# Extra TensorE work in the pipelined edge-group step of a GNN message-passing kernel

A Trainium2 kernel in raw Bass, reviewed for correctness before it was run.

## The reference

~~~python
import numpy as np
import jax
import jax.numpy as jnp
def _softmax(x, axis=-1):
    return jax.nn.softmax(x, axis=axis)
def _gelu(x):
    return jax.nn.gelu(x, approximate=True)
def _silu(x):
    return jax.nn.silu(x)
def _sigmoid(x):
    return jax.nn.sigmoid(x)
def _layernorm(x, axis=-1, eps=1e-05):
    m = jnp.mean(x, axis=axis, keepdims=True)
    v = jnp.var(x, axis=axis, keepdims=True)
    return (x - m) / jnp.sqrt(v + eps)
def _scatter_add(tgt, idx, src, axis=0):
    return tgt.at[idx].add(src)
def _segment_sum(src, seg, n):
    return jax.ops.segment_sum(src, seg, n)
kernel_name = 'mk_gnn_preln_d1_gnn_r8_6d69e6'
def setup_inputs(seed: int=0):
    np.random.seed(seed)
    _w = jnp.asarray
    def _rec_inputs():
        import jax
        import jax.numpy as jnp
        _gk = jax.random.key(seed)
        x = -0.0005121 + 1.001 * jax.random.normal(jax.random.fold_in(_gk, 1), (6250, 64), jnp.float32)
        src = jax.random.randint(jax.random.fold_in(_gk, 2), (200000,), 0, 6250, jnp.int32)
        dst = jnp.minimum((6250 * jax.random.uniform(jax.random.fold_in(_gk, 3), (200000,)) ** 2.0).astype(jnp.int32), 49999)
        _o = jnp.argsort(dst, stable=True)
        src = src[_o]
        dst = dst[_o]
        edge_attr_8 = -4.12889e-05 + 1 * jax.random.normal(jax.random.fold_in(_gk, 12), (200000, 8), jnp.float32)
        return (x, src, dst, edge_attr_8)
    x, src, dst, edge_attr_8 = _rec_inputs()
    def _L0_gnn_setup():
        import jax, jax.numpy as jnp
        import numpy as np
        N_NODES = 6250
        N_EDGES = 100000
        D = 64
        N_BASIS = 8
        key = jax.random.key(seed)
        ks = jax.random.split(key, 16)
        inp = {'p': jax.random.normal(ks[0], (N_NODES, D), dtype=jnp.float32), 'idx_i': jax.random.randint(ks[1], (N_EDGES,), 0, N_NODES), 'idx_j': jax.random.randint(ks[2], (N_EDGES,), 0, N_NODES), 'basis': jax.random.normal(ks[3], (N_EDGES, N_BASIS), dtype=jnp.float32), 'pp_W1': jax.random.normal(ks[4], (D, D), dtype=jnp.float32) / np.sqrt(D), 'pp_b1': jnp.zeros((D,), dtype=jnp.float32), 'pp_W2': jax.random.normal(ks[5], (D, D), dtype=jnp.float32) / np.sqrt(D), 'pp_b2': jnp.zeros((D,), dtype=jnp.float32), 'pi_W1': jax.random.normal(ks[6], (2 * D, D), dtype=jnp.float32) / np.sqrt(2 * D), 'pi_b1': jnp.zeros((D,), dtype=jnp.float32), 'pi_W2': jax.random.normal(ks[7], (D, D), dtype=jnp.float32) / np.sqrt(D), 'pi_b2': jnp.zeros((D,), dtype=jnp.float32), 'pi_W3': jax.random.normal(ks[8], (D, D * N_BASIS), dtype=jnp.float32) / np.sqrt(D), 'ii_W1': jax.random.normal(ks[9], (D, D), dtype=jnp.float32) / np.sqrt(D), 'ii_b1': jnp.zeros((D,), dtype=jnp.float32), 'ii_W2': jax.random.normal(ks[10], (D, D), dtype=jnp.float32) / np.sqrt(D), 'ii_b2': jnp.zeros((D,), dtype=jnp.float32)}
        return inp
    _L0_gnn_all = _L0_gnn_setup()
    _L0_gnn_in = {k: v for k, v in _L0_gnn_all.items() if k in ('pp_W1', 'pp_b1', 'pp_W2', 'pp_b2', 'pi_W1', 'pi_b1', 'pi_W2', 'pi_b2', 'pi_W3', 'ii_W1', 'ii_b1', 'ii_W2', 'ii_b2')}
    del _L0_gnn_all
    return {'x': x, 'src': src, 'dst': dst, 'edge_attr_8': edge_attr_8, 'L0_gnn_pp_W1': _L0_gnn_in['pp_W1'], 'L0_gnn_pp_b1': _L0_gnn_in['pp_b1'], 'L0_gnn_pp_W2': _L0_gnn_in['pp_W2'], 'L0_gnn_pp_b2': _L0_gnn_in['pp_b2'], 'L0_gnn_pi_W1': _L0_gnn_in['pi_W1'], 'L0_gnn_pi_b1': _L0_gnn_in['pi_b1'], 'L0_gnn_pi_W2': _L0_gnn_in['pi_W2'], 'L0_gnn_pi_b2': _L0_gnn_in['pi_b2'], 'L0_gnn_pi_W3': _L0_gnn_in['pi_W3'], 'L0_gnn_ii_W1': _L0_gnn_in['ii_W1'], 'L0_gnn_ii_b1': _L0_gnn_in['ii_b1'], 'L0_gnn_ii_W2': _L0_gnn_in['ii_W2'], 'L0_gnn_ii_b2': _L0_gnn_in['ii_b2']}
def reference(x, src, dst, edge_attr_8, L0_gnn_pp_W1, L0_gnn_pp_b1, L0_gnn_pp_W2, L0_gnn_pp_b2, L0_gnn_pi_W1, L0_gnn_pi_b1, L0_gnn_pi_W2, L0_gnn_pi_b2, L0_gnn_pi_W3, L0_gnn_ii_W1, L0_gnn_ii_b1, L0_gnn_ii_W2, L0_gnn_ii_b2):
    import jax
    import jax.numpy as jnp
    def _L0_gnn_ref(p, idx_i, idx_j, basis, pp_W1, pp_b1, pp_W2, pp_b2, pi_W1, pi_b1, pi_W2, pi_b2, pi_W3, ii_W1, ii_b1, ii_W2, ii_b2):
        import jax, jax.numpy as jnp
        import numpy as np
        N_NODES = 6250
        N_EDGES = 100000
        D = 64
        N_BASIS = 8
        p1 = jnp.tanh(p @ pp_W1 + pp_b1) @ pp_W2 + pp_b2
        inter = jnp.concatenate([p1[idx_i], p1[idx_j]], axis=-1)
        inter = inter @ pi_W1 + pi_b1
        inter = inter @ pi_W2 + pi_b2
        inter = inter @ pi_W3
        inter = inter.reshape(inter.shape[0], D, N_BASIS)
        i1 = jnp.einsum('ecb,eb->ec', inter, basis)
        i1 = jnp.tanh(i1 @ ii_W1 + ii_b1) @ ii_W2 + ii_b2
        out = jax.ops.segment_sum(i1, idx_j, num_segments=p1.shape[0])
        return out
    h = jnp.maximum(_layernorm(x, axis=-1), 0.0)
    x = x + _L0_gnn_ref(h, src, dst, edge_attr_8, L0_gnn_pp_W1, L0_gnn_pp_b1, L0_gnn_pp_W2, L0_gnn_pp_b2, L0_gnn_pi_W1, L0_gnn_pi_b1, L0_gnn_pi_W2, L0_gnn_pi_b2, L0_gnn_pi_W3, L0_gnn_ii_W1, L0_gnn_ii_b1, L0_gnn_ii_W2, L0_gnn_ii_b2)
    return x
_drawn_inputs = setup_inputs
def setup_inputs(seed=0):
    import zlib
    import numpy as np
    out = dict(_drawn_inputs(seed))
    spreads = {'L0_gnn_pp_b1': (0.0, 0.1),
     'L0_gnn_pp_b2': (0.0, 0.1),
     'L0_gnn_pi_b1': (0.0, 0.1),
     'L0_gnn_pi_b2': (0.0, 0.1),
     'L0_gnn_ii_b1': (0.0, 0.1),
     'L0_gnn_ii_b2': (0.0, 0.1)}
    factors = {}
    for name, (base, spread) in spreads.items():
        noise = np.random.default_rng([zlib.crc32(name.encode()), seed]).standard_normal(out[name].shape)
        drawn = base * np.exp(spread * noise) if base else spread * noise
        out[name] = jnp.asarray(drawn.astype(out[name].dtype))
    for name, factor in factors.items():
        out[name] = (out[name] * factor).astype(out[name].dtype)
    return out
~~~

## The kernel before

This version passed the check below.

Parts that the change does not touch are left out, as marked.

~~~python
from contextlib import ExitStack
import numpy as np
import concourse.bass as bass
from concourse import mybir
def program(nc, x, src, dst, edge_attr, pp_W1, pp_b1, pp_W2, pp_b2, pi_W1, pi_b1, pi_W2, pi_b2, pi_W3,
            ii_W1, ii_b1, ii_W2, ii_b2, out, u_tab, v_tab, loc_tab):
    f32, i32, u32, bf16 = mybir.dt.float32, mybir.dt.int32, mybir.dt.uint32, mybir.dt.bfloat16
    ALU, ACT, AX = mybir.AluOpType, mybir.ActivationFunctionType, mybir.AxisListType
    N, D = x.shape
    E, NB = edge_attr.shape
    P = 128
    EPS = 1e-5
    NPP = 50
    NP = N // NPP
    PAIRS = NPP // 2
    CHUNKS = [(q, min(4, PAIRS - q)) for q in range(0, PAIRS, 4)]
    NC = len(CHUNKS)
    HALF = 24
    X_CUTS = [0, 8, 24, 50]
    ON_ACT = (5, 6)
    SHARES = (slice(0, 112), slice(112, NP))
    TILES = 4
    GE = P * TILES
    FULL = E // GE
    PART = (E - FULL * GE) // TILES
    NG = FULL + 1
    RB = 4
    RQ = -(-NG // RB)
    W = P // 3
    BW = 512
    NBLK = -(-N // BW)
    F = NB * D
    FC = F // P
    NBT = TILES * NB
    QT = P // TILES
    UR = 8
    VR = 4
    HR = 4
    BR = 8
    BT = 4
    PIECE = 16
    PIECES = -(-FULL // PIECE)
    LD = 8
    UN = UR
    LOOP_END = NG // UN * UN
    VPR = 4
# ... lines 47 to 49 left out
    with ctx:
        def sb(name, shape, dt=f32):
            return ctx.enter_context(nc.sbuf_tensor(name, shape, dt))
        def sem(name):
            return ctx.enter_context(nc.semaphore(name))
# ... lines 55 to 64 left out
        ident = sb("ident", [P, P])
        ident_b = sb("ident_b", [P, P], bf16)
        iota_f = sb("iota_f", [P, BW])
        iota_i = sb("iota_i", [P, 2], i32)
        iota_p = sb("iota_p", [P, 3])
        iota_8 = sb("iota_8", [P, 1])
        spread = sb("spread", [P, NB, D], bf16)
        g_sb = sb("g_sb", [P, FC, D])
        w_out = sb("w_out", [D + 1, D])
# ... lines 74 to 124 left out
        spread_ps = ctx.enter_context(nc.psum_tensor("spread_ps", [P, TILES, FC * P], f32))
        bank = [spread_ps[:, i, :] for i in range(TILES)] + [
            ctx.enter_context(nc.psum_tensor(f"bank{i}", [P, 512], f32))[:, :] for i in range(TILES, 8)]
        s_ps = [bank[4][:, 0:2 * P], bank[5][:, 0:2 * P]]
        z_ps, t_ps = bank[6][:, 0:2 * P], bank[6][:, 2 * P:2 * P + TILES * D]
        seg_ps = bank[7][0:D + 1, 0:W]
# ... lines 131 to 217 left out
        V_STORES = [32 * len(range(i, NC, VPR)) for i in range(VPR)]
        N_WEIGHTS = 8
        STEPS = range(NG + 5)
# ... lines 221 to 327 left out
        def _(pool):
# ... lines 329 to 340 left out
            nc.gpsimd.iota(iota_f[:], pattern=[[1, BW]], base=0, channel_multiplier=0,
                           allow_small_or_imprecise_dtypes=True)
            nc.gpsimd.memset(b_parts[:], 0.0)
            nc.gpsimd.memset(t_sb[:], 1.0)
# ... lines 345 to 383 left out
        def _(act):
# ... lines 385 to 484 left out
            def copy_st(r):
                tiles = st_sb[:, r, :].rearrange("p (a q j e) -> p j q a e", a=TILES, q=2, j=2)
                for j in range(2):
                    part = slice(j * D, (j + 1) * D)
                    for h in range(2):
                        last = nc.scalar.activation(tiles[h * D:(h + 1) * D, j], s_ps[r][part].rearrange(
                            "p (q a e) -> p q a e", q=2, a=TILES), ACT.Identity, bias=s_bias[part, 0:1])
                return last
# ... lines 493 to 519 left out
        def _(dve):
# ... lines 521 to 574 left out
            dve.wait_ge(consts, 1)
            nc.vector.tensor_copy(ident_b[:], ident[:])
            nc.vector.tensor_copy(iota_p[:, 0:1], iota_i[:, 0:1])
            nc.vector.tensor_scalar(iota_i[:, 1:2], iota_i[:, 0:1], NB - 1, None, ALU.bitwise_and)
# ... lines 579 to 605 left out
            dve.wait_ge(consts, 2)
            nc.vector.tensor_scalar(spread[:], iota_f[:, 0:NB].unsqueeze(2).to_broadcast([P, NB, D]),
                                    iota_8[:, 0:1], None, ALU.is_equal).then_inc(made, 1)
            u_copy(4)
# ... lines 610 to 784 left out
                        dve.drain()
                        nc.vector.tensor_scalar(dhot[:], dhot[:], -float(BW), None, ALU.add)
                        dve.wait_ge(g_seg, g * NBLK + blk + 2)
                        block_sums = acc_all[0:D + 1, bass.ds(blk * BW, BW)]
                        nc.vector.tensor_tensor(block_sums, block_sums, blk_ps, ALU.add)
                        dve.drain()
            dve.drain().then_inc(acc_ready, 1)
            for c in range(7):
                n = min(8, NPP - 8 * c) * D
                dve.wait_ge(y_ps, c + 1)
                nc.vector.tensor_tensor(x_sb[:, c * 512:c * 512 + n], x_sb[:, c * 512:c * 512 + n],
                                        bank[c][0:NP, 0:n], ALU.add).then_inc(y_ready, 1)
        @block.tensor
        def _(pe):
            TWICE = (slice(0, D), slice(D, P))
            def transposes(c):
                q0, n = CHUNKS[c]
                if c in ON_ACT:
                    pe.wait_ge(normed_a, ON_ACT.index(c) + 1)
                else:
                    pe.wait_ge(normed_v, len([k for k in range(c) if k not in ON_ACT]) + 1)
                if c >= 2:
                    pe.wait_ge(ht_ready, c - 1)
                for q in range(n):
                    last = nc.tensor.transpose(
                        bank[c % 2][:, q * NP:(q + 1) * NP],
                        xn[:, 2 * (q0 + q):2 * (q0 + q) + 2, :].rearrange("p i d -> p (i d)"), ident[0:NP, 0:NP])
                last.then_inc(ht_ps_ready, 1)
            def layer1(c):
                n = CHUNKS[c][1] * NP
                pe.wait_ge(ht_ready, c + 1)
                if c >= 2:
                    pe.wait_ge(a_ready, c - 1)
                if c == 0:
                    pe.wait_ge(w1_in, 48)
                nc.tensor.matmul(bank[2 + c % 2][:, 0:n], w1[:], h_t[:, c % 2, 0:n], start=True,
                                 stop=True).then_inc(a_ps_ready, 1)
            def layer2(c, side, to):
                q0, n = CHUNKS[c]
                for q in range(n):
                    last = nc.tensor.matmul(
                        to[0:NP, q * 2 * D:(q + 1) * 2 * D].rearrange("p (i d) -> p i d", d=D),
                        a_t[:, (q0 + q) * NP:(q0 + q + 1) * NP], uvw[:, :, side * D:(side + 1) * D],
                        start=True, stop=True)
                return last
            def u_rows_of(c):
                pe.wait_ge(a_ready, c + 1)
                if c == 0:
                    pe.wait_ge(wprep_act, 3)
                if c >= 2:
                    pe.wait_ge(u_ready, c - 1)
                layer2(c, 0, bank[4 + c % 2]).then_inc(u_ps_ready, 1)
            def v_rows_of(c):
                if c >= 4:
                    pe.wait_ge(v_rested, c - 3)
                layer2(c, 1, bank[c % 4]).then_inc(v_ps_ready, 1)
            pe.wait_ge(consts, 1)
            pe.wait_ge(w2_in, 48)
            for k in range(3):
                last = nc.tensor.transpose(bank[6][0:D, k * D:(k + 1) * D], wraw[:, k, :], ident[0:D, 0:D])
            last.then_inc(wprep_pe, 1)
            pe.wait_ge(wprep_act, 1)
            for k in range(2):
                last = nc.tensor.matmul(bank[6][0:D, k * D:(k + 1) * D], wt[:, 1 + k, :], p2[:], start=True,
                                        stop=True)
            last.then_inc(wprep_pe, 1)
            pe.wait_ge(wprep_act, 2)
            for half in TWICE:
                last = nc.tensor.matmul(bank[6][half, 128:128 + P], wt[:, 0, :],
                                        a12[:].rearrange("p a d -> p (a d)"), start=True, stop=True)
            last.then_inc(wprep_pe, 1)
            transposes(0)
            layer1(0)
            transposes(1)
            layer1(1)
            transposes(2)
            for c in range(3, NC + 2):
                if c < NC:
                    transposes(c)
                if c - 1 < NC:
                    layer1(c - 1)
                if c == 3:
                    u_rows_of(0)
                u_rows_of(c - 2)
            pe.wait_ge(rows_done, 1)
            for b in range(RB):
                n = min(RQ, NG - b * RQ)
                for r, k in ((3, 3), (2, 2)):
                    last = nc.tensor.transpose(bank[k][0:1, b * RQ:b * RQ + n], rowst[0:n, r, b:b + 1],
                                               ident[0:n, 0:n])
            last.then_inc(starts_ps, 1)
            v_rows_of(0)
            v_rows_of(1)
            pe.wait_ge(weights_in, 16 * N_WEIGHTS)
            for half in TWICE:
                const = bank[6][half, 0:1]
                nc.tensor.matmul(const, a12[:, 0, :], b2col[:], start=True, stop=False)
                nc.tensor.matmul(const, a12[:, 1, :], b2col[:], start=False, stop=False)
                nc.tensor.matmul(const, p2[:], pb1col[:], start=False, stop=False)
                nc.tensor.matmul(const, b2row[:], ones1[:, 0:1], start=False, stop=True)
            for b in range(NB):
                last = nc.tensor.transpose(bank[7][0:D, b * D:(b + 1) * D],
                                           w3[:].rearrange("k (c b) -> k b c", b=NB)[:, b, :], ident[0:D, 0:D])
            last.then_inc(wprep_pe, 1)
            pe.wait_ge(flag_ready, 1)
            pe.wait_ge(base_read, 1)
            v_rows_of(2)
            v_rows_of(3)
            pe.wait_ge(wprep_act, 4)
            for c in range(FC):
                last = nc.tensor.matmul(bank[7][:, c * D:(c + 1) * D], w3t[:, c * P:(c + 1) * P], iw1[:], start=True,
                                        stop=True)
            last.then_inc(wprep_pe, 1)
            for c in range(4, NC):
                v_rows_of(c)
            pe.wait_ge(loc_made, 1)
            pe.wait_ge(wprep_act, 5)
            pe.wait_ge(u_ready, NC)
            for a in range(TILES):
                for b in range(RB):
                    n = min(RQ, NG - b * RQ)
                    last = nc.tensor.matmul(bank[4 + a][:, b * RQ:b * RQ + n], loc_rows[0:n, b, a, :],
                                            ident_b[0:n, 0:n], start=True, stop=True)
            last.then_inc(loc_ps, 1)
            pe.wait_ge(made, 1)
            pe.wait_ge(wprep_act, 5)
            pe.wait_ge(v_rested, NC)
            is_fast = pe.value_load(fast[0:1, 0:1], min_val=0, max_val=1)
            def has_group(n, u, lag, first, last_pass):
                if first:
                    return u >= lag
                return not last_pass or n + u - lag < NG
            def sum_v(u):
                for q in range(2):
                    for j in range(2):
                        tile = 2 * q + j
                        nc.tensor.matmul(
                            s_ps[u % 2][TWICE[j], q * P:(q + 1) * P].rearrange("k (a e) -> k a e", a=TILES),
                            v_win[:, u % VR, :],
                            hot_t[:, u % 2, :].rearrange("w (a t e) -> w t a e", a=TILES, t=TILES)[:, tile],
                            start=(q == 0), stop=False)
            def place_rows(rows, r, alone):
                for q in range(2):
                    last = nc.tensor.matmul(s_ps[r][:, q * P:(q + 1) * P],
                                            rows[:, 2 * q:2 * q + 2, :].rearrange("p j k -> p (j k)"), ident[:],
                                            start=alone and q == 0, stop=(q == 1))
                return last
            def spread_basis(r):
                for c in range(FC):
                    for a in range(TILES):
                        q = slice(QT * a, QT * a + 3 * NB)
                        last = nc.tensor.matmul(spread_ps[:, a, c * P:(c + 1) * P],
                                                spread[q, 2 * c:2 * c + 2, :].rearrange("p b k -> p (b k)"),
                                                bt_sb[q, r, :], start=True, stop=True)
                return last
            def z_group(r):
                for c in range(FC):
                    for h in range(2):
                        last = nc.tensor.matmul(z_ps[h * D:(h + 1) * D, 0:2 * P], g_sb[:, c, :],
                                                o_sb[:, r, c, 2 * h * P:(2 * h + 2) * P],
                                                start=(c == 0), stop=(c == FC - 1))
                return last
            def t_transposes(r):
                for q in range(2):
                    last = nc.tensor.transpose(t_ps[:, q * P:(q + 1) * P], tt_sb[:, r, q * P:(q + 1) * P], ident[:])
                return last
            def step(n, u, first, last_pass):
                def of(lag):
                    return has_group(n, u, lag, first, last_pass)
                def seen(lag, more=0):
                    return n + (u - lag + 1 + more)
                if of(0):
                    pe.wait_ge(v_in[u % VR], n * (16 // VR) + 16 * (u // VR + 1))
                    pe.wait_ge(hot_t_ready, seen(0))
                    if of(2):
                        pe.wait_ge(st_ready, seen(2))
                    sum_v(u)
                    pe.wait_ge(u_in[u], n * (64 // UR) + 64)
                    place_rows(u_rows[:, u, :, :], u % 2, False).then_inc(s_ready, 1)
                if of(1):
                    if (u - 1) % BT == 0:
                        pe.wait_ge(turned, (n >> 2) + ((u - 1) // BT + 1))
                    if of(2):
                        pe.wait_ge(o_ready, seen(2))
                    spread_basis((u - 1) % BR).then_inc(spread_ready, 1)
                if of(2):
                    pe.wait_ge(o_ready, seen(2))
                    if of(3):
                        pe.wait_ge(t_ready, seen(3))
                    z_group(u % 2).then_inc(z_ready, 1)
                if of(3):
                    pe.wait_ge(t_ready, seen(3))
                    pe.wait_ge(hot_ready, seen(3))
                    if of(4):
                        pe.wait_ge(acc_done, seen(4))
                    for j in range(TILES):
                        last = nc.tensor.matmul(seg_ps, t_sb[:, (u - 3) % 2, j, :], hot[:, (u - 3) % HR, j, :],
                                                start=(j == 0), stop=(j == TILES - 1))
                    last.then_inc(seg_ready, 1)
                if of(2):
                    pe.wait_ge(tt_ready, seen(2))
                    t_transposes(u % 2).then_inc(t_ps_ready, 1)
            with pe.If(is_fast):
                pe.wait_ge(loc_ready, 1)
                for u in range(UN):
                    step(0, u, True, False)
                with pe.Fori(UN, LOOP_END, UN) as n:
                    for u in range(UN):
                        step(n, u, False, False)
                for n in range(LOOP_END, NG + 5, UN):
                    for u in range(UN):
                        step(n, u, False, True)
            with pe.Else():
                with pe.Fori(0, NG) as g:
                    pe.wait_ge(g_s, g + 1)
                    place_rows(s_sb, 0, True).then_inc(g_ps, 1)
                    pe.wait_ge(g_turned, g + 1)
                    spread_basis(0).then_inc(g_spread, 1)
                    pe.wait_ge(g_o, g + 1)
                    z_group(0).then_inc(g_z, 1)
                    pe.wait_ge(g_tt, g + 1)
                    t_transposes(0).then_inc(g_tps, 1)
                    pe.wait_ge(g_t, g + 1)
                    pe.sem_inc(held, 1)
                    with pe.Fori(0, NBLK) as blk:
                        pe.wait_ge(g_hot, g * NBLK + blk + 1)
                        for j in range(TILES):
                            last = nc.tensor.matmul(blk_ps, t_sb[:, 0, j, :], hot_blk[:, j, :],
                                                    start=(j == 0), stop=(j == TILES - 1))
                        last.then_inc(g_seg, 1)
            pe.wait_ge(acc_ready, 1)
            nodes = acc[:, 0:N].rearrange("c (p i) -> c i p", i=NPP)
            for c in range(7):
                for i in range(8 * c, min(8 * c + 8, NPP)):
                    for part in (slice(0, D), slice(D, NP)):
                        last = nc.tensor.matmul(bank[c][part, (i - 8 * c) * D:(i - 8 * c + 1) * D],
                                                nodes[:, i, part], w_out[:], start=True, stop=True)
                last.then_inc(y_ps, 1)
NAMES = ["x", "src", "dst", "edge_attr_8"] + ["L0_gnn_" + n for n in (
    "pp_W1", "pp_b1", "pp_W2", "pp_b2", "pi_W1", "pi_b1", "pi_W2", "pi_b2", "pi_W3", "ii_W1", "ii_b1", "ii_W2",
    "ii_b2")]
def kernel(**inputs):
    import concourse.bacc as bacc
    from concourse.bass_utils import run_bass_kernel_spmd
    nc = bacc.Bacc("TRN2", target_bir_lowering=False, num_devices=1)
    arrays = {n: np.ascontiguousarray(inputs[n]) for n in NAMES}
    aps = [nc.dram_tensor(n, arrays[n].shape, mybir.dt.from_np(arrays[n].dtype), kind="ExternalInput").ap()
           for n in NAMES]
    n_nodes, d = arrays["x"].shape
    f32 = mybir.dt.float32
    out = nc.dram_tensor("out", (n_nodes, d), f32, kind="ExternalOutput").ap()
    u_tab = nc.dram_tensor("u_tab", (n_nodes, d), f32).ap()
    v_tab = nc.dram_tensor("v_tab", (n_nodes, 3, d), mybir.dt.bfloat16).ap()
    loc_tab = nc.dram_tensor("loc_tab", (392, 512), mybir.dt.bfloat16).ap()
    program(nc, *aps, out, u_tab, v_tab, loc_tab)
    r = run_bass_kernel_spmd(nc, [arrays], core_ids=[0])
    return r.results[0]["out"]
~~~

## The change

The fast path runs groups of 512 edges through a software pipeline in which TensorE must wait for ScalarE's tanh before it can transpose the result. The change gives TensorE a matmul to run just before that wait, so that the array stays active and its clock stays up. The operands are two constants already in SBUF, `ident_b` and a slice of `spread`. The product goes to the S accumulator of the current parity and nothing uses it; the next group of that parity starts its accumulation afresh.

~~~diff
--- before.py
+++ after.py
@@ -981,8 +981,10 @@
                         last = nc.tensor.matmul(seg_ps, t_sb[:, (u - 3) % 2, j, :], hot[:, (u - 3) % HR, j, :],
                                                 start=(j == 0), stop=(j == TILES - 1))
                     last.then_inc(seg_ready, 1)
                 if of(2):
+                    nc.tensor.matmul(s_ps[u % 2], ident_b[:], spread[:, 0:4, :].rearrange("p b k -> p (b k)"),
+                                     start=True, stop=True)
                     pe.wait_ge(tt_ready, seen(2))
                     t_transposes(u % 2).then_inc(t_ps_ready, 1)
             with pe.If(is_fast):
                 pe.wait_ge(loc_ready, 1)
~~~

## The check

The check is the build for the chip, then a run in the instruction-level simulator with its race detector on. The run must end, and the outputs must be finite and agree with the reference within bounds. The ways it can end:

A. it passes
B. a data race: two accesses to the same memory (SBUF, PSUM or DRAM) that nothing orders, a PSUM bank conflict among them
C. a semaphore race: a wait that different increments can meet, or an increment or clear that is not ordered with a wait and can change what the wait sees
D. deadlock or hang: instructions wait on each other for ever, whether the build finds the cycle, the simulator stops, or the run times out
E. NaN or inf turns up in an output or on the way
F. wrong values: finite, but they differ from the reference by more than the check allows
G. a read of memory that was never written or still holds another tile's data, or an access out of bounds
H. the build refuses the kernel: no space, an operand or instruction that the hardware rules do not allow, or a check of the builder such as low-precision accumulation
I. the chip stops the program with an error

## The review, before the run

**Least trusted: the output of the new matmul, `s_ps[u % 2]`.**

In step g = n + u the order on TensorE is as follows.

1. `pe.wait_ge(st_ready, seen(2))`, which asks for g - 1 copies: groups 0 to g - 2 have left S.
2. `sum_v(u)` and `place_rows(...)` write group g into `s_ps[u % 2]`, and the last matmul does `.then_inc(s_ready, 1)`.
3. `spread_basis` for g - 1, `z_group` for g - 2, and the `seg_ps` matmuls for g - 3.
4. The new matmul, with `start=True`, over all 128 partitions and columns 0:256 of the same `s_ps[u % 2]`.

The reader of group g is ScalarE in `copy_st(r)`: four activations with input `s_ps[r][part]`. They may begin only after the `s_ready` increment of step 2. The new matmul therefore overwrites S of group g after it was handed over. It needs a wait for `st_ready` of at least g + 1, and there is none. The protocol releases this buffer two steps later, in step g + 2, where `seen(2)` equals g + 1.

**Could another wait order it indirectly?** Take n = 0, u = 2, the first trip on which `of(2)` holds. After `s_ready` reaches 3, the `turned` wait is skipped because (u - 1) % 4 = 1. `o_ready` is awaited at `seen(2)` = 1, the product of group 0. `of(3)` is false, so no `t_ready`, `hot_ready` or `acc_done` wait runs. A finished group 0 says nothing about ScalarE's copy of group 2, which reads `s_ps[0]`.

In later steps `pe.wait_ge(t_ready, seen(3))` concerns group g - 3. It could help only if ScalarE incremented it after `copy_st` of group g. The ScalarE loop is not shown, but step 2 has no such wait at all. `tt_ready` is awaited after the matmul, too late to protect the copy.

So a PE write and an ACT read of bank 4 (bank 5 for odd u) are unordered. They share bank and all four quadrants, which is also a PSUM collision under the Trainium skill's "PSUM — Partial Sum Buffer". If the write wins, ScalarE copies a one-hot pattern into `st_sb` in place of S, and the values are wrong too. Spread and z matmuls may give ScalarE time to finish, but time is not an order.

**Other checks**
- Build: `ident_b` [128, 128] and `spread[:, 0:4, :]` as [128, 256] are both bf16; the output is 256 fp32 columns in one bank. Legal.
- Operands: `pe.wait_ge(made, 1)` precedes the loop, `ident_b` is copied earlier on VectorE than `spread`, and no shown code rewrites either. No unwritten read.
- Accumulation bits: the next `sum_v` into that bank begins both halves with `start=(q == 0)`, so bits left by the extra matmul are cleared. No group is open at that point, since `place_rows` ended with `stop=(q == 1)`.
- Other banks: spread uses 0 to 3, z and t use 6, seg uses 7; none is touched.
- Semaphores: the matmul has no increment and no wait, so every count is unchanged and no cycle is added.
- Tail: E = 200000 gives NG = 391 and LOOP_END = 384. In steps 391 and 392 `of(0)` is false; the wait on `o_ready` for g - 2 should imply that its S was already copied, so the trouble is in steps 2 to 390.
- Final phase: `bank[4]` and `bank[5]` are rewritten by TensorE itself with `start=True`, in program order.
- Numerics: the product is finite (0 or 1), so NaN is unlikely even when the write wins.

**Repair:** all eight banks are in use, so the matmul needs either a PSUM region TensorE already owns at that point, or a wait for group g's `st_ready` before it.

Chances: A 4%, B 89%, C 1%, D 1%, E 0.5%, F 3%, G 0.5%, H 0.5%, I 0.5%.

Forecast: B.

## The result

The version failed with a data race.

~~~text
PsumBankConflict: PSUM bank conflict (core 0): PE WRITE(bank4) and the earlier Activation READ(bank4) both use PSUM bank 4, partitions 0-31, and nothing orders them: the earlier instruction is Activation instruction #69 and engine PE is only synchronized with Activation instructions through #63. Two engines may not access one 2048-byte PSUM bank within the same 32-partition quadrant at the same time, reads included and whether or not their bytes overlap (here partitions 0-63 on Activation and 0-127 on PE): the bank is one single-ported RAM per partition and the hardware does not arbitrate. On trn2 the NEFF runs to completion and NRT reports TRAINIUM_NC_ERROR_TYPE_PSUM_COLLISION (NRT_EXEC_COMPLETED_WITH_ERR, code 1004), a colliding read can return corrupted data and a colliding Activation or DVE write is mostly dropped; measured for every pairing of a PE write, an Activation read or write and a DVE read or write in one block, clean across quadrants and across banks. Order the two with a semaphore wait, or put them on different banks. (neuron-cc's scheduler fences such pairs, in a pass concourse does not run; Tile serializes the accesses to each PSUM bank.)
Prior Instruction I-12262 : ACT Activation out=[dt.float32@st_sb_set+65536:[[1024, 64], [64, 2], [128, 4], [1, 32]]] in=[dt.float32@bank4_set:[[512, 64], [1, 256]], dt.float32@s_bias_set:[[1, 64], [1, 1]], 1, 0] func=ActivationFunctionType.Identity 
Current Instruction I-27919 :  PE Matmult out=[dt.float32@bank4_set:[[512, 128], [1, 256]]] in=[dt.bfloat16@spread_set:[[512, 128], [1, 256]], dt.bfloat16@ident_b_set:[[128, 128], [1, 128]]] start_tensor_calc=True stop_tensor_calc=True tile_size=(128, 128) tile_position=(0, 0) 
~~~

## The repair

A later version passed the same check. Against the failing version:

~~~diff
--- before.py
+++ after.py
@@ -975,21 +975,23 @@
                 if of(3):
                     pe.wait_ge(t_ready, seen(3))
                     pe.wait_ge(hot_ready, seen(3))
                     if of(4):
                         pe.wait_ge(acc_done, seen(4))
                     for j in range(TILES):
                         last = nc.tensor.matmul(seg_ps, t_sb[:, (u - 3) % 2, j, :], hot[:, (u - 3) % HR, j, :],
                                                 start=(j == 0), stop=(j == TILES - 1))
                     last.then_inc(seg_ready, 1)
+                if of(1) and of(2):
+                    pe.wait_ge(st_ready, seen(1))
+                    nc.tensor.matmul(s_ps[(u - 1) % 2], ident_b[:], spread[:, 0:4, :].rearrange("p b k -> p (b k)"),
+                                     start=True, stop=True)
                 if of(2):
-                    nc.tensor.matmul(s_ps[u % 2], ident_b[:], spread[:, 0:4, :].rearrange("p b k -> p (b k)"),
-                                     start=True, stop=True)
                     pe.wait_ge(tt_ready, seen(2))
                     t_transposes(u % 2).then_inc(t_ps_ready, 1)
             with pe.If(is_fast):
                 pe.wait_ge(loc_ready, 1)
                 for u in range(UN):
                     step(0, u, True, False)
                 with pe.Fori(UN, LOOP_END, UN) as n:
                     for u in range(UN):
                         step(n, u, False, False)
~~~

## Why

**The fault.** The added lines are

`nc.tensor.matmul(s_ps[u % 2], ident_b[:], spread[:, 0:4, :].rearrange("p b k -> p (b k)"), start=True, stop=True)`

placed before `pe.wait_ge(tt_ready, seen(2))`. Call the step g = n + u. Earlier in the same step, `sum_v(u)` and `place_rows(...)` put group g into `s_ps[u % 2]`. The last of them does `.then_inc(s_ready, 1)`, which hands the bank to ScalarE. `copy_st` then reads it in four activations.

Before the added matmul, the only wait in the step on ScalarE's copies is `pe.wait_ge(st_ready, seen(2))`. There `seen(2)` is g - 1, so it covers groups 0 to g - 2. Group g's copy is covered only when the count reaches g + 1, and `sum_v` first asks for that in step g + 2. The `o_ready` wait is for `seen(2)` and the `t_ready` and `hot_ready` waits for `seen(3)`, so they concern groups g - 2 and g - 3. The `tt_ready` wait comes after the matmul. Nothing orders the TensorE write after the copy of group g.

**The message.** The prior instruction reads 64 partitions of `bank4_set`, columns 0 to 255, takes its bias from `s_bias_set`, and writes `st_sb_set+65536`. With a row of 1024 elements, that offset is partition 64, r = 0. This is the `j = 0`, `h = 1` activation of `copy_st(0)`. Bank 4 is `s_ps[0]`, so u is even. The current instruction is the added matmul, with operands `spread_set` and `ident_b_set`. PE was synchronized with Activation only through #63 and the read is #69. In simulated order the read came first. The complaint is the missing order, not an observed wrong value.

**The repair.** It changes the target to `s_ps[(u - 1) % 2]` and adds `pe.wait_ge(st_ready, seen(1))`. `seen(1)` is g, so the copies of groups 0 to g - 1 are done. The bank of the other parity holds group g - 1, whose copy has therefore ended. Its next writer is `sum_v` in step g + 1 (after steps 390 and 391, the final phase's matmuls), on the same engine in program order, and it begins with `start=(q == 0)` (`start=True` in the final phase). This cures the race: a real wait stands between ScalarE's reads and the write, and no one reads the product.

Both halves are needed. With the old target, a wait for g would still leave group g's copy open. With the new target and no wait, the step has asked `st_ready` only for g - 1 copies, so by that wait group g - 1 would be open; in step 2, where no `t_ready` wait runs, no other wait shown covers it. Neither half has been run alone.

As long as step g + 1 has a group of its own, the value g is the one that it asks for in its own `st_ready` wait, and the repair makes that wait earlier. In steps 390 and 391 the wait is new: it asks for 390 and 391 copies, and there are 391 groups. It now stands before `t_transposes` of group g - 2, and the passing run shows no cycle arose.

The guard `of(1)` serves the tail and not the race. With NG = 391, step 392 has `of(2)` true and `of(1)` false. Without the guard it would wait for 392 copies of 391 groups and hang (not run). In the first pass, `of(2)` already implies `of(1)`.

**Not settled.** The message does not name the loop trip. The gap from #63 to #69 fits four copies of one group and two of the next, but ScalarE's loop is left out, so that count cannot be closed. No run shows whether outputs would have been wrong. A wait for `st_ready` of g + 1 with the old target, in the steps where `of(0)` holds, should also order the two (not run), at the price of TensorE waiting for the copy just requested.

## On a chip

Yes, it can do harm. The Trainium skill's "PSUM — Partial Sum Buffer" reports that a TensorE write overlapping a ScalarE read of one bank and quadrant raises `PSUM_COLLISION` (status 1004) and that the colliding reads mostly return wrong data. By the code, a write that lands before the copy would also put the constant pattern, plus the bias, into `st_sb` in place of S; no chip run of this kernel is shown.

## The review in hindsight

The review was right in both letter and cause. The deciding step was the comparison of the release count with the wait that was present: it worked out that `seen(2)` is g - 1 before `sum_v`, and stated that the matmul "needs a wait for `st_ready` of at least g + 1, and there is none". It then tested the other waits for an indirect order, with n = 0, u = 2 counted out, before calling the bank unordered.

It also named the right pair, a PE write and an ACT read of bank 4 for even u. It refused to let the spread and z matmuls stand in for an order. The message bears that out, since the read did come earlier and was still unordered.

Its repair line allowed for "a PSUM region TensorE already owns at that point" or a wait for group g. The repair that passed is a mixture: the other parity's bank, with a wait for group g - 1. That is a choice which the review did not spell out, and no error in its reasoning.

## What to carry to other kernels

A filler matmul whose product nobody reads is still a write to its PSUM bank, so find who was last handed that bank and which wait shows that they have finished. With double-buffered accumulators, write the wait as a count of finished groups and compare it with the group now in that buffer; the buffer just signalled as ready is the one in use. An earlier read in simulated time is no order, and different engines need a wait between them per bank and quadrant, reads included. When a new wait is added to a pipelined step, check in the drain steps that the count it asks for is still reached.
